# A change to a kernel

A Trainium2 kernel in raw Bass. Each change is traced through the code before it is run; then its result is given, and at the end why.

## The inputs

From the reference program:

~~~python
kernel_name = 'mk_adj_preln_d4_adj_r2_b3a1ae'
~~~

The reference program's inputs, by name, type and shape:

~~~text
x: float32 [16, 512, 64]
adj: float32 [16, 512, 512]
L0_gnn_weight: float32 [4, 1, 64, 64]
L0_gnn_bias: float32 [1, 1, 64]
L1_gnn_enc_w: float32 [64, 128]
L1_gnn_enc_b: float32 [128]
L1_gnn_a1_wv: float32 [128, 128]
L1_gnn_a1_bv: float32 [128]
L1_gnn_a1_wk: float32 [128, 128]
L1_gnn_a1_bk: float32 [128]
L1_gnn_a1_wq: float32 [128, 128]
L1_gnn_a1_bq: float32 [128]
L1_gnn_a2_wv: float32 [128, 128]
L1_gnn_a2_bv: float32 [128]
L1_gnn_a2_wk: float32 [128, 128]
L1_gnn_a2_bk: float32 [128]
L1_gnn_a2_wq: float32 [128, 128]
L1_gnn_a2_bq: float32 [128]
L1_gnn_m_w1: float32 [256, 128]
L1_gnn_m_b1: float32 [128]
L1_gnn_m_w2: float32 [128, 128]
L1_gnn_m_b2: float32 [128]
L1_gnn_m_w3: float32 [128, 64]
L1_gnn_m_b3: float32 [64]
L2_gnn_kernel: float32 [64, 64]
~~~

## The kernel

This version passes the check below. Parts that the changes do not touch are left out, as marked.

~~~python
from contextlib import ExitStack
import numpy as np
import concourse.bass as bass
from concourse import mybir
F32 = mybir.dt.float32
F32R = mybir.dt.float32r
BF16 = mybir.dt.bfloat16
ALU = mybir.AluOpType
ACT = mybir.ActivationFunctionType
P = 128
SLOTS = 3
EPS = 1e-5
NEG = 9000000000000000.0
# ... lines 14 to 39 stand in the diff
        self.n = SLOTS * turn + off
        self.slot = off % SLOTS
        self.round = turn + off // SLOTS
class Chain:
# ... lines 44 to 47 left out
    def add(self, ins):
        ins.then_inc(self.sem, 1)
        self.made += 1
        assert self.made <= self.per
    def so_far(self):
        return self.base + self.made
    def end(self):
        assert self.made == self.per, (self.made, self.per)
def graph_layers(nc, x, adj, cheb_w, cheb_b, enc_w, enc_b, att_w, att_b, w1, b1, w2, b2, w3, b3,
                 gcn_w, out):
    B, N, C = x.shape
    H = enc_w.shape[1]
    K = cheb_w.shape[0]
    RB = N // P
# ... lines 62 to 65 left out
    with ExitStack() as ctx:
        def sb(name, shape, dt=F32):
            return ctx.enter_context(nc.sbuf_tensor(name, shape, dt))
        def sem(name):
            return ctx.enter_context(nc.semaphore(name))
        ident = sb("ident", [P, P])
        ones_bf = sb("ones_bf", [P, P], BF16)
# ... lines 73 to 80 left out
        att_ws = [[sb(f"att_w{a}{k}", [H, H]) for k in range(3)] for a in range(2)]
        w1_s = sb("w1_s", [H, 2, H])
        w2_s = sb("w2_s", [H, H])
        w3_s = sb("w3_s", [H, C])
        gcn_ws = sb("gcn_ws", [C, C])
        enc_bs = sb("enc_bs", [H, 1])
        kq_bs = [[None] + [sb(f"kq_b{a}{k}", [H, 1]) for k in (1, 2)] for a in range(2)]
        b1_s = sb("b1_s", [H, 1])
        b2_s = sb("b2_s", [H, 1])
# ... lines 90 to 96 stand in the diff
        at_lo = [sb(f"at_lo{s}", [P, RB, N], F32R) for s in range(SLOTS)]
        x_in = [sb(f"x_in{s}", [P, RB, C]) for s in range(SLOTS)]
        x_b = sb("x_b", [P, RB, C])
        x1 = [sb(f"x1_{s}", [P, RB, C]) for s in range(SLOTS)]
# ... lines 101 to 109 stand in the diff
        d_m2 = sb("d_m2", [P, RB])
        d_neg = sb("d_neg", [P, RB])
        d_root = sb("d_root", [P, RB])
        stats = {t: sb(f"stats_{t}", [P, RB, 6]) for t in ("pre", "post")}
        meanvar = {t: sb(f"meanvar_{t}", [P, RB, 2]) for t in ("pre", "post")}
        vareps = {t: sb(f"vareps_{t}", [P, RB]) for t in ("pre", "post")}
        rstd = {t: sb(f"rstd_{t}", [P, RB]) for t in ("pre", "post")}
        centred = {t: sb(f"centred_{t}", [P, RB, C]) for t in ("pre", "post")}
        h_nat = {"pre": sb("h_nat_pre", [P, RB, 2, C]), "post": sb("h_nat_post", [P, RB, C])}
        h_t = {"pre": sb("h_t_pre", [P, N], F32R), "post": sb("h_t_post", [C, N])}
        u_pair = {t: sb(f"u_pair_{t}", [P, RB, 2, C], F32R) for t in ("pre", "post")}
        y_t = {t: sb(f"y_t_{t}", [P, N]) for t in ("pre", "post")}
# ... lines 122 to 124 left out
        e2 = sb("e2", [P, RB, C])
        e1 = sb("e1", [P, RB, C])
# ... lines 127 to 134 stand in the diff
        probs = negz
        total = sb("total", [P, RB])
        inv_total = sb("inv_total", [P, RB])
        pt_hi = sb("pt_hi", [P, RB, N], F32R)
        pt_lo = sb("pt_lo", [P, RB, N], F32R)
        inv_row = sb("inv_row", [P, N])
        z1_t = sb("z1_t", [P, N])
        z2_t = sb("z2_t", [P, N])
        x2 = sb("x2", [P, RB, C])
# ... lines 144 to 153 stand in the diff
        weights_split = sem("weights_split")
        a_loaded = [sem(f"a_loaded{s}") for s in range(SLOTS)]
        x_loaded = [sem(f"x_loaded{s}") for s in range(SLOTS)]
        out_sent = [sem(f"out_sent{s}") for s in range(SLOTS)]
        at_ready = sem("at_ready")
        ht_ready = {t: sem(f"ht_ready_{t}") for t in ("pre", "post")}
        cheb_ready = sem("cheb_ready")
        y_ready = {t: sem(f"y_ready_{t}") for t in ("pre", "post")}
        prop_ready = sem("prop_ready")
        enc_ready = sem("enc_ready")
        qk_ready = sem("qk_ready")
        v_ready = sem("v_ready")
        scores_ready = sem("scores_ready")
        pt_ready = sem("pt_ready")
# ... lines 168 to 170 left out
        gcn_ready = sem("gcn_ready")
        last_ready = sem("last_ready")
        rowsums = sem("rowsums")
        at_copied = sem("at_copied")
        ht_copied = {t: sem(f"ht_copied_{t}") for t in ("pre", "post")}
        y_copied = {t: sem(f"y_copied_{t}") for t in ("pre", "post")}
        h1_done = sem("h1_done")
        qkv_done = sem("qkv_done")
        probs_done = sem("probs_done")
        pt_copied = sem("pt_copied")
        inv_copied = sem("inv_copied")
        z_done = sem("z_done")
        var_ready = {t: sem(f"var_ready_{t}") for t in ("pre", "post")}
        h_ready = {t: sem(f"h_ready_{t}") for t in ("pre", "post")}
        at_split = sem("at_split")
        ht_split = sem("ht_split")
        u_split = {t: sem(f"u_split_{t}") for t in ("pre", "post")}
        pt_split = sem("pt_split")
# ... lines 189 to 192 left out
        biased = sem("biased")
        inv_done = sem("inv_done")
        attended = sem("attended")
        x2_done = sem("x2_done")
# ... lines 197 to 199 left out
        dve_pre = Chain(sem("dve_pre"), 2 * 6 + 9 + 3)
        dve_post = Chain(sem("dve_post"), 2 * 5 + 3 + 2)
        gate_done = sem("gate_done")
        xb_done = sem("xb_done")
        x1b_done = sem("x1b_done")
        dinv_done = sem("dinv_done")
# ... lines 206 to 211 stand in the diff
            return per_channel.unsqueeze(1).to_broadcast([P, RB, C])
        def rows(ps):
            return ps[:, 0:RB * C].rearrange("p (i c) -> p i c", c=C)
        def cheb_part(k):
            return pre_ps[:, :, :].rearrange("p a (i k c) -> p (a i) k c", i=RB // 2, c=C)[:, :, k, :]
        def walk(engine, steps, chains=None):
            chains = chains or {}
# ... lines 219 to 226 stand in the diff
                for name in ORDER[engine]:
                    g = graphs[stage_of[name]]
                    if g is not None:
                        steps[stage_of[name]][name](g)
                for stage, chain in chains.items():
# ... lines 232 to 241 stand in the diff
            one(Graph(0, 2), Graph(0, 1), Graph(0, 0))
            with eng.Fori(0, (B - 4) // SLOTS) as turn:
                for u in range(2, 2 + SLOTS):
# ... lines 245 to 296 left out
        def _(pool):
            gp = nc.gpsimd
            gp.memset(ident[:], 0.0).then_inc(consts_done, 1)
            gp.memset(ones_bf[:], 1.0).then_inc(consts_done, 1)
            gp.memset(nhalf[:], -0.5).then_inc(consts_done, 1)
            for a in range(2):
                gp.memset(bv_rows[a][:], 0.0).then_inc(consts_done, 1)
# ... lines 304 to 307 left out
            gp.tensor_tensor(fold[:], ident[:, 0:C], ident[:, C:P], ALU.add).then_inc(consts_done, 1)
            pool.wait_ge(weights_in, 16 * n_small)
            def scale_norm(t, k):
                def f(g):
                    pool.wait_ge(var_ready[t], 2 * g.n + k + 1)
                    gp.tensor_tensor(rstd[t][:], vareps[t][:], nhalf[:, 0:RB], ALU.pow)\
                        .then_inc(rstd_done[t], 1)
                    src = {"pre": (x_in[g.slot], x1[g.slot]), "post": (x2, x3)}[t][k]
                    gp.tensor_tensor(centred[t][:], src[:], meanvar[t][:, :, 0:1].to_broadcast([P, RB, C]),
                                     ALU.subtract).then_inc(rstd_done[t], 1)
# ... lines 318 to 324 stand in the diff
            def inverse_roots(g):
                pool.wait_ge(rowsums, 4 * g.n + 4)
# ... lines 327 to 334 left out
                pool_pre.add(gp.tensor_scalar(d_neg[:], d[:, 0:RB], -1.0, None, ALU.mult))
                pool_pre.add(gp.tensor_tensor(d_root[:], d[:, 0:RB], rs[:, 0:RB], ALU.mult))
# ... lines 337 to 351 stand in the diff
                split(k_t, k_hi, k_lo, g, a, 1)
            def values(g, a):
                split(v_n, v_hi, v_lo, g, a, 2)
            def add_mlp_bias(g):
                pool.wait_ge(x1_done, g.n + 1)
                gp.tensor_tensor(x1b[g.slot][:], x1[g.slot][:], over_rows(b3_s[:]), ALU.add)\
                    .then_inc(x1b_done, 1)
            rounds(pool, walk("gpsimd", {
# ... lines 360 to 367 stand in the diff
            sc = nc.scalar
            act.wait_ge(weights_in, 16 * n_small)
# ... lines 370 to 374 left out
                return f
            def row_sum(i):
# ... lines 377 to 385 stand in the diff
                return f
            def copy_ht(t, k, per, ps):
                def f(g):
                    act.wait_ge(ht_ready[t], per * g.n + k + 1)
                    sc.activation(h_t[t][:], ps, ACT.Copy).then_inc(ht_copied[t], 1)
                return f
            def copy_y(t, k, per, ps):
                def f(g):
                    act.wait_ge(y_ready[t], per * g.n + k + 1)
                    sc.activation(y_t[t][:], ps, ACT.Copy).then_inc(y_copied[t], 1)
# ... lines 396 to 415 stand in the diff
                return f
            def copy_pt(i):
# ... lines 418 to 429 stand in the diff
                    sc.activation(to[:], ps[:], ACT.Relu, bias=bias[:]).then_inc(z_done, 1)
                return f
            rounds(act, walk("scalar", {
                "pre": {"copy_at0": copy_at(0), "row_sum0": row_sum(0), "copy_at1": copy_at(1),
# ... lines 434 to 436 left out
                        "cheb_copy3": copy_y("pre", 0, 3, pre_ps[:, 0, :]),
                        "cheb_copy2": copy_y("pre", 1, 3, pre_ps[:, 0, :]),
# ... lines 439 to 452 stand in the diff
            ve = nc.vector
# ... lines 454 to 493 left out
            def norm_apply(t, chain, g, k):
# ... lines 495 to 498 left out
                if t == "post":
                    one.then_inc(h_ready[t], 1)
# ... lines 501 to 503 left out
                ve.tensor_copy(h_nat[t][:, :, 1, :], to).then_inc(h_ready[t], 1)
# ... lines 505 to 511 left out
            def split_ht(g, k):
                dve.wait_ge(ht_copied["pre"], 2 * g.n + k + 1)
                ve.tensor_tensor(h_t["pre"][C:P, :], pre_ps[C:P, 0, :],
                                 h_t["pre"][C:P, :].bitcast(F32), ALU.subtract).then_inc(ht_split, 1)
            def split_u(t, chain, u):
                chain.add(ve.tensor_copy(u_pair[t][:, :, 0, :], u[:]))
                dve.wait_ge(chain.sem, chain.so_far())
                ve.tensor_tensor(u_pair[t][:, :, 1, :], u[:], u_pair[t][:, :, 0, :].bitcast(F32),
                                 ALU.subtract).then_inc(u_split[t], 1)
            def stats_cheb(g):
# ... lines 522 to 528 stand in the diff
                d = over_blocks(dinv[g.slot][:, 0:RB])
                dve.wait_ge(cheb_ready, g.n + 1)
                dve.wait_ge(dinv_done, g.n + 1)
                ve.tensor_tensor(c3[:], cheb_part(3), d, ALU.mult).then_inc(cheb_taken, 1)
                ve.tensor_tensor(e2[:], cheb_part(2), d, ALU.mult).then_inc(cheb_taken, 1)
                ve.tensor_tensor(e1[:], cheb_part(1), d, ALU.mult).then_inc(cheb_taken, 1)
                dve.wait_ge(xb_done, g.n + 1)
                ve.tensor_tensor(f0[:], cheb_part(0), x_b[:], ALU.add).then_inc(cheb_taken, 1)
# ... lines 537 to 540 left out
            def cheb_fold3(g):
                dve.wait_ge(prop_ready, 3 * g.n + 1)
                dve_pre.add(ve.tensor_tensor(tmp[:], rows(pre_ps[:, 1, :]), over_blocks(d_m2[:]), ALU.mult))
                dve.wait_ge(dve_pre.sem, dve_pre.so_far())
                ve.tensor_tensor(c2[:], tmp[:], e2[:], ALU.add).then_inc(c_ready, 1)
# ... lines 546 to 548 left out
            def cheb_fold2(g):
                dve.wait_ge(prop_ready, 3 * g.n + 2)
                dve_pre.add(ve.tensor_tensor(tmp[:], rows(pre_ps[:, 1, :]), over_blocks(d_m2[:]), ALU.mult))
                dve.wait_ge(dve_pre.sem, dve_pre.so_far())
                ve.tensor_tensor(c1[:], tmp[:], e1[:], ALU.add).then_inc(c_ready, 1)
# ... lines 554 to 556 left out
                dve.wait_ge(dve_pre.sem, dve_pre.so_far())
                dve_pre.add(ve.tensor_tensor(tmp[:], tmp[:], over_blocks(d_root[:]), ALU.mult))
                dve.wait_ge(dve_pre.sem, dve_pre.so_far())
                dve.wait_ge(cheb_taken, 4 * g.n + 4)
                dve_pre.add(ve.tensor_tensor(f0[:], f0[:], tmp[:], ALU.add))
            def cheb_fold1(g):
                dve.wait_ge(prop_ready, 3 * g.n + 3)
                dve.wait_ge(dve_pre.sem, dve_pre.so_far())
                dve_pre.add(ve.tensor_tensor(tmp[:], rows(pre_ps[:, 1, :]), over_blocks(d_neg[:]), ALU.mult))
                dve.wait_ge(dve_pre.sem, dve_pre.so_far())
                ve.tensor_tensor(x1[g.slot][:], tmp[:], f0[:], ALU.add).then_inc(x1_done, 1)
            def stats_enc(g):
# ... lines 569 to 572 left out
            def mask(i):
                return lambda g, a: mask_rows(g, a, i)
# ... lines 575 to 585 stand in the diff
                                        ALU.add, ALU.min, negmax[:, i:i + 1]).then_inc(biased, 1)
            def split_pt(i):
                return lambda g, a: split_rows(g, a, i)
# ... lines 589 to 608 stand in the diff
            def gcn_norm(g):
# ... lines 610 to 623 stand in the diff
                ve.scalar_tensor_tensor(x3[:], s2[:], 0.0, x2[:], ALU.max, ALU.add).then_inc(x3_done, 1)
            def stats_last(g):
                dve.wait_ge(x3_done, g.n + 1)
                norm_stats("post", dve_post, g, 1, x3)
            def last_norm(g):
                norm_apply("post", dve_post, g, 1)
                dve.wait_ge(h_ready["post"], 2 * g.n + 2)
# ... lines 631 to 642 stand in the diff
                        "split_at1": split_at(1), "split_at2": split_at(2), "split_at3": split_at(3),
                        "cheb_ht": lambda g: split_ht(g, 0), "cheb_weights": cheb_weights,
# ... lines 645 to 657 stand in the diff
            pe.wait_ge(consts_done, 7)
            pe.wait_ge(weights_split, 4)
            pe.wait_ge(weights_in, 16 * n_small)
            pe.wait_ge(bias_rows, n_bias_rows)
# ... lines 662 to 668 stand in the diff
                    for i in range(RB):
                        mm = te.transpose(pre_ps[:, j % 2, i * P:(i + 1) * P],
                                          a_nat[g.slot][:, i, j * P:(j + 1) * P], ident[:])
                    mm.then_inc(at_ready, 1)
                return f
            def turn_h(t, ready, bank):
                times = 2 if t == "pre" else 1
                pe.wait_ge(h_ready[t], ready)
                hold(pe)
                for i in range(RB):
                    src = h_nat[t][:, i, :, :].rearrange("p a c -> p (a c)") \
                        if times == 2 else h_nat[t][:, i, :]
                    mm = te.transpose(bank[0:times * C, i * P:(i + 1) * P], src, ident[:])
                mm.then_inc(ht_ready[t], 1)
            def cheb_ht(g):
                pe.wait_ge(at_split, 4 * g.n + 3)
                turn_h("pre", 2 * g.n + 1, pre_ps[:, 0, :])
            def cheb_weights(g):
# ... lines 687 to 696 left out
            def propagate(t, g, ready, bank):
                pe.wait_ge(u_split[t], ready)
                for j in range(RB):
                    for at in (at_hi, at_lo):
                        mm = te.matmul(bank, u_pair[t][:, j, :, :].rearrange("p a c -> p (a c)"),
                                       at[g.slot][:, j, :],
                                       start=(j == 0 and at is at_hi), stop=(j == RB - 1 and at is at_lo))
                mm.then_inc(y_ready[t], 1)
            def fold_up(t, ready, bank):
                pe.wait_ge(y_copied[t], ready)
                for i in range(RB):
                    mm = te.matmul(bank[:, i * C:(i + 1) * C], y_t[t][:, i * P:(i + 1) * P], fold[:],
                                   start=True, stop=True)
                return mm
            def cheb_prop3(g):
# ... lines 712 to 715 left out
            def cheb_fold(k):
                return lambda g: fold_up("pre", 3 * g.n + k, pre_ps[:, 1, :]).then_inc(prop_ready, 1)
            def enc_ht(g):
                turn_h("pre", 2 * g.n + 2, pre_ps[:, 0, :])
            def encode(g):
                pe.wait_ge(ht_split, 2 * g.n + 2)
                te.matmul(pre_ps[:, 1, :], enc_hi[:], h_t["pre"][:], start=True, stop=False)
# ... lines 723 to 776 stand in the diff
                pe.wait_ge(qkv_split, 6 * g.n + 3 * a + 3)
# ... lines 778 to 822 stand in the diff
                        "cheb_prop3": cheb_prop3, "cheb_fold3": cheb_fold(1),
# ... lines 824 to 834 stand in the diff
_INS = ["x", "adj", "L0_gnn_weight", "L0_gnn_bias", "L1_gnn_enc_w", "L1_gnn_enc_b",
# ... lines 836 to 860 left out
~~~

## The check

Each version is built for the chip and then run in the instruction-level simulator with its race detector on. The run must end, and the outputs must be finite and agree with the reference within bounds. A version can fail by a data race, a semaphore race, a deadlock, NaN or inf, wrong values, a read of memory that it has not written, or a refusal by the build. The simulator fills memory that was never written with NaN and refuses most reads of bytes that still belong to an earlier tile.

## Change 1, to the kernel above

~~~diff
--- before.py
+++ after.py
@@ -14,26 +14,26 @@
 TINY = float(np.finfo(np.float32).tiny)
 ORDER = {
     "tensor": """
-        queries_keys.1 mlp1 values.1 turn_a0 scores0.1 turn_a1 mlp2 scores1.1 scores2.1 mlp3 turn0.1
-        scores3.1 turn1.1 turn_a2 turn2.1 gcn_ht turn_a3 turn3.1 gcn_weights spread_inv.1 attend.1
-        gcn_prop queries_keys.2 values.2 cheb_ht scores0.2 scores1.2 cheb_weights cheb_prop3
-        gcn_fold scores2.2 turn0.2 cheb_fold3 cheb_prop2 scores3.2 turn1.2 cheb_fold2 cheb_prop1
-        last_prop turn2.2 cheb_fold1 turn3.2 spread_inv.2 enc_ht last_fold encode attend.2""".split(),
+        queries.1 scores0.2 scores1.2 keys.1 turn_a0 scores2.2 turn_a1 turn0.2 values.1 scores3.2
+        turn1.2 turn2.2 turn_a2 turn3.2 spread_inv.2 attend.2 turn_a3 scores0.1 scores1.1 mlp1 mlp2
+        scores2.1 turn0.1 mlp3 cheb_ht scores3.1 cheb_weights turn1.1 cheb_prop3 gcn_ht gcn_weights
+        turn2.1 cheb_fold3 cheb_prop2 gcn_prop turn3.1 spread_inv.1 cheb_fold2 gcn_fold cheb_prop1
+        attend.1 cheb_fold1 queries.2 keys.2 last_prop values.2 enc_ht last_fold encode""".split(),
     "scalar": """
-        queries_keys.1 mlp1 values.1 mlp2 copy_at0 exp0.1 exp1.1 copy_pt0.1 row_sum0 copy_at1 exp2.1
-        copy_pt1.1 row_sum1 copy_at2 exp3.1 gcn_ht copy_pt2.1 row_sum2 copy_at3 copy_pt3.1
-        copy_inv.1 row_sum3 queries_keys.2 values.2 gcn_copy cheb_ht exp0.2 cheb_copy3 exp1.2
-        copy_pt0.2 cheb_copy2 exp2.2 copy_pt1.2 cheb_copy1 exp3.2 copy_pt2.2 last_copy enc_ht
-        copy_pt3.2 copy_inv.2 encode""".split(),
+        queries.1 keys.1 exp0.2 values.1 copy_at0 exp1.2 copy_pt0.2 row_sum0 copy_at1 exp2.2
+        copy_pt1.2 exp3.2 copy_pt2.2 row_sum1 copy_at2 copy_pt3.2 copy_inv.2 row_sum2 mlp1 copy_at3
+        exp0.1 mlp2 row_sum3 exp1.1 copy_pt0.1 cheb_ht exp2.1 copy_pt1.1 gcn_ht cheb_copy3 exp3.1
+        copy_pt2.1 cheb_copy2 gcn_copy copy_pt3.1 copy_inv.1 cheb_copy1 queries.2 keys.2 last_copy
+        values.2 enc_ht encode""".split(),
     "vector": """
-        stats_cheb norm_cheb mask0.1 split_at0 mask1.1 mlp3 mask2.1 stats_gcn split_at1 split_pt0.1
-        norm_gcn mask3.1 split_pt1.1 split_at2 split_pt2.1 invert.1 gcn_weights split_pt3.1
-        split_at3 attend.1 cheb_ht cheb_weights mask0.2 gcn_fold mask1.2 cheb_fold3 stats_last
-        mask2.2 split_pt0.2 cheb_fold2 norm_last mask3.2 split_pt1.2 cheb_fold1 stats_enc
-        split_pt2.2 invert.2 norm_enc enc_ht last_fold split_pt3.2 attend.2""".split(),
+        stats_cheb norm_cheb mask0.2 mask1.2 mask2.2 split_at0 split_pt0.2 mask3.2 split_at1
+        split_pt1.2 split_pt2.2 invert.2 split_at2 split_pt3.2 attend.2 mask0.1 split_at3 mask1.1
+        mlp3 stats_gcn mask2.1 cheb_ht split_pt0.1 norm_gcn cheb_weights mask3.1 split_pt1.1
+        gcn_weights cheb_fold3 split_pt2.1 invert.1 cheb_fold2 gcn_fold split_pt3.1 attend.1
+        stats_last cheb_fold1 norm_last stats_enc norm_enc enc_ht last_fold""".split(),
     "gpsimd": """
-        mask_bias split_qk.1 norm_cheb split_v.1 add_cheb_bias norm_gcn split_qk.2 inverse_roots
-        split_v.2 norm_last norm_enc add_mlp_bias""".split(),
+        mask_bias.2 norm_cheb split_qk.1 split_v.1 add_cheb_bias mask_bias.1 inverse_roots norm_gcn
+        norm_last norm_enc split_qk.2 add_mlp_bias split_v.2""".split(),
 }
 class Graph:
     def __init__(self, turn, off):
@@ -90,7 +90,6 @@
         cheb_bs = sb("cheb_bs", [P, C])
         b3_s = sb("b3_s", [P, C])
         bv_f = [sb(f"bv_f{a}", [P, H]) for a in range(2)]
-        bv_r = [sb(f"bv_r{a}", [P, H]) for a in range(2)]
         bv_rows = [sb(f"bv_rows{a}", [P, RB, H], BF16) for a in range(2)]
         a_nat = [sb(f"a_nat{s}", [P, RB, N]) for s in range(SLOTS)]
         at_hi = [sb(f"at_hi{s}", [P, RB, N], F32R) for s in range(SLOTS)]
@@ -101,9 +100,7 @@
         x1b = [sb(f"x1b_{s}", [P, RB, C]) for s in range(SLOTS)]
         rs = sb("rs", [P, 2 * RB])
         dinv = [sb(f"dinv{s}", [P, 2 * RB]) for s in range(SLOTS)]
-        h1_t = [sb(f"h1_t{s}", [P, N]) for s in range(SLOTS)]
         h2_t = [sb(f"h2_t{s}", [P, N]) for s in range(SLOTS)]
-        h3_t = [sb(f"h3_t{s}", [P, N]) for s in range(SLOTS)]
         x_out = [sb(f"x_out{s}", [P, RB, C]) for s in range(SLOTS)]
         junk = sb("junk", [P, N], BF16)
         positive = sb("positive", [P, RB])
@@ -127,8 +124,11 @@
         f0 = sb("f0", [P, RB, C])
         tmp = sb("tmp", [P, RB, C])
         q_t, k_t, v_n = (sb(n, [P, N]) for n in ("q_t", "k_t", "v_n"))
-        q_hi, k_hi, v_hi = (sb(n, [P, N], F32R) for n in ("q_hi", "k_hi", "v_hi"))
-        q_lo, k_lo, v_lo = (sb(n, [P, N], F32R) for n in ("q_lo", "k_lo", "v_lo"))
+        q_hi, k_hi, v_hi, q_lo, k_lo, v_lo = (
+            [sb(f"{n}{a}", [P, N], F32R) for a in range(2)]
+            for n in ("q_hi", "k_hi", "v_hi", "q_lo", "k_lo", "v_lo"))
+        h1_t = sb("h1_t", [P, N])
+        h3_t = sb("h3_t", [P, N])
         gate = sb("gate", [P, RB, N])
         negz = sb("negz", [P, RB, N])
         negmax = sb("negmax", [P, RB])
@@ -144,10 +144,14 @@
         x3 = sb("x3", [P, RB, C])
         u2 = sb("u2", [P, RB, C])
         s2 = sb("s2", [P, RB, C])
-        last = sb("last", [P, RB, C])
-        att_ps = [ctx.enter_context(nc.psum_tensor(f"att_ps{k}", [P, N], F32)) for k in range(4)]
+        last = s2
+        def bank(name):
+            return ctx.enter_context(nc.psum_tensor(name, [P, N], F32))
+        score_ps = [bank(f"score_ps{k}") for k in range(2)]
+        turn_ps = [bank(f"turn_ps{k}") for k in range(2)]
+        qkv_ps = bank("qkv_ps")
+        post_ps = bank("post_ps")
         pre_ps = ctx.enter_context(nc.psum_tensor("pre_ps", [P, 2, N], F32))
-        post_ps = [ctx.enter_context(nc.psum_tensor(f"post_ps{k}", [P, N], F32)) for k in range(2)]
         weights_in = sem("weights_in")
         consts_done = sem("consts_done")
         bias_rows = sem("bias_rows")
@@ -206,6 +210,8 @@
         qkv_split = sem("qkv_split")
         rstd_done = {t: sem(f"rstd_done_{t}") for t in ("pre", "post")}
         pool_pre = Chain(sem("pool_pre"), 7)
+        def follows(g, a=0):
+            return not isinstance(g.n, int) or g.n > 0 or a > 0
         def over_blocks(per_row):
             return per_row.unsqueeze(2).to_broadcast([P, RB, C])
         def over_rows(per_channel):
@@ -219,8 +225,8 @@
             stage_of = {name: stage for stage, own in steps.items() for name in own}
             for own in steps.values():
                 assert [n for n in ORDER[engine] if n in own] == list(own), (engine, list(own))
-            def one(g_pre, g_att, g_post):
-                graphs = {"pre": g_pre, "att": g_att, "post": g_post}
+            def one(g_pre, g_mid, g_end):
+                graphs = {"pre": g_pre, "mid": g_mid, "end": g_end}
                 for stage, chain in chains.items():
                     if graphs[stage] is not None:
                         chain.begin(graphs[stage])
@@ -232,10 +238,10 @@
                     if graphs[stage] is not None:
                         chain.end()
             return one
-        def layers(**steps):
-            def bind(f, a):
+        def layer(a, **steps):
+            def bind(f):
                 return lambda g: f(g, a)
-            return {f"{name}.{a + 1}": bind(f, a) for a in range(2) for name, f in steps.items()}
+            return {f"{name}.{a + 1}": bind(f) for name, f in steps.items()}
         def rounds(eng, one):
             one(Graph(0, 0), None, None)
             one(Graph(0, 1), Graph(0, 0), None)
@@ -318,7 +324,7 @@
                 return f
             def add_cheb_bias(g):
                 pool.wait_ge(x_loaded[g.slot], 16 * (g.round + 1))
-                if not isinstance(g.n, int) or g.n > 0:
+                if follows(g):
                     pool.wait_ge(x1_done, g.n)
                 gp.tensor_tensor(x_b[:], x_in[g.slot][:], over_rows(cheb_bs[:]), ALU.add)\
                     .then_inc(xb_done, 1)
@@ -337,15 +343,15 @@
                 pool_pre.add(gp.tensor_scalar(d_m2[:], d[:, 0:RB], -2.0, None, ALU.mult))
                 pool.wait_ge(pool_pre.sem, pool_pre.so_far())
                 gp.tensor_tensor(d_m2[:], d_m2[:], d[:, 0:RB], ALU.mult).then_inc(dinv_done, 1)
-            def mask_bias(g):
-                if not isinstance(g.n, int) or g.n > 0:
-                    pool.wait_ge(biased, 8 * g.n)
+            def mask_bias(g, a):
+                if follows(g, a):
+                    pool.wait_ge(biased, 8 * g.n + 4 * a)
                     hold(pool)
                 gp.tensor_scalar(gate[:], a_nat[g.slot][:], -1.0, NEG, ALU.add, ALU.mult)\
                     .then_inc(gate_done, 1)
             def split(whole, high, low, g, a, k):
                 pool.wait_ge(qkv_done, 12 * g.n + 6 * a + 2 * k + 2)
-                gp.tensor_tensor(low[:], whole[:], high[:].bitcast(F32), ALU.subtract)\
+                gp.tensor_tensor(low[a][:], whole[:], high[a][:].bitcast(F32), ALU.subtract)\
                     .then_inc(qkv_split, 1)
             def queries_keys(g, a):
                 split(q_t, q_hi, q_lo, g, a, 0)
@@ -360,8 +366,10 @@
                 "pre": {"norm_cheb": scale_norm("pre", 0), "add_cheb_bias": add_cheb_bias,
                         "inverse_roots": inverse_roots, "norm_enc": scale_norm("pre", 1),
                         "add_mlp_bias": add_mlp_bias},
-                "att": {"mask_bias": mask_bias, **layers(split_qk=queries_keys, split_v=values)},
-                "post": {"norm_gcn": scale_norm("post", 0), "norm_last": scale_norm("post", 1)},
+                "mid": {**layer(0, split_qk=queries_keys, split_v=values, mask_bias=mask_bias),
+                        **layer(1, split_qk=queries_keys, split_v=values)},
+                "end": {**layer(1, mask_bias=mask_bias),
+                        "norm_gcn": scale_norm("post", 0), "norm_last": scale_norm("post", 1)},
             }, {"pre": pool_pre}))
         @block.scalar
         def _(act):
@@ -377,9 +385,9 @@
                 def f(g):
                     if i == 0:
                         act.wait_ge(a_loaded[g.slot], 16 * (g.round + 1))
-                        if not isinstance(g.n, int) or g.n > 0:
+                        if follows(g):
                             act.wait_ge(dinv_done, g.n)
-                    if i or not isinstance(g.n, int) or g.n > 0:
+                    if i or follows(g):
                         act.wait_ge(rowsums, 4 * g.n + i)
                     sc.activation(junk[:], a_nat[g.slot][:, i, :], ACT.Copy,
                                   accum_out=rs[:, i:i + 1]).then_inc(rowsums, 1)
@@ -396,20 +404,28 @@
                 return f
             def encode(g):
                 act.wait_ge(enc_ready, g.n + 1)
-                sc.activation(h1_t[g.slot][:], pre_ps[:, 1, :], ACT.Tanh, bias=enc_bs[:])\
+                if follows(g):
+                    act.wait_ge(v_ready, 2 * g.n - 1)
+                sc.activation(h1_t[:], pre_ps[:, 1, :], ACT.Tanh, bias=enc_bs[:])\
                     .then_inc(h1_done, 1)
-            def queries_keys(g, a):
-                for k, (whole, high, which) in enumerate(((q_t, q_hi, 2), (k_t, k_hi, 1))):
-                    act.wait_ge(qk_ready, 4 * g.n + 2 * a + k + 1)
-                    for to in (high, whole):
-                        sc.activation(to[:], att_ps[k][:], ACT.Tanh, bias=kq_bs[a][which][:])\
-                            .then_inc(qkv_done, 1)
+            def take(g, a, k, whole, high, bias):
+                for n, to in enumerate((high[a], whole)):
+                    if n and follows(g, a):
+                        act.wait_ge(qkv_split, 6 * g.n + 3 * a + k - 2)
+                    sc.activation(to[:], qkv_ps[:], ACT.Tanh, **bias).then_inc(qkv_done, 1)
+            def queries(g, a):
+                act.wait_ge(qk_ready, 4 * g.n + 2 * a + 1)
+                take(g, a, 0, q_t, q_hi, {"bias": kq_bs[a][2][:]})
+            def keys(g, a):
+                act.wait_ge(qk_ready, 4 * g.n + 2 * a + 2)
+                take(g, a, 1, k_t, k_hi, {"bias": kq_bs[a][1][:]})
             def values(g, a):
                 act.wait_ge(v_ready, 2 * g.n + a + 1)
-                for to in (v_hi, v_n):
-                    sc.activation(to[:], att_ps[2][:], ACT.Tanh).then_inc(qkv_done, 1)
+                take(g, a, 2, v_n, v_hi, {})
             def exponent(i):
                 def f(g, a):
+                    if i == 0 and follows(g, a):
+                        act.wait_ge(inv_done, 2 * g.n + a)
                     act.wait_ge(biased, 8 * g.n + 4 * a + i + 1)
                     sc.activation(probs[:, i, :], negz[:, i, :], ACT.Exp, bias=negmax[:, i:i + 1],
                                   scale=-1.0, accum_out=total[:, i:i + 1]).then_inc(probs_done, 1)
@@ -418,12 +434,12 @@
                 def f(g, a):
                     act.wait_ge(pt_ready, 8 * g.n + 4 * a + i + 1)
                     sc.activation(pt_hi[:, :, i * P:(i + 1) * P],
-                                  att_ps[2 + i % 2][:].rearrange("p (j n) -> p j n", n=P), ACT.Copy)\
+                                  turn_ps[i % 2][:].rearrange("p (j n) -> p j n", n=P), ACT.Copy)\
                         .then_inc(pt_copied, 1)
                 return f
             def copy_inv(g, a):
                 act.wait_ge(inv_ready, 2 * g.n + a + 1)
-                sc.activation(inv_row[:], att_ps[1][:], ACT.Copy).then_inc(inv_copied, 1)
+                sc.activation(inv_row[:], turn_ps[1][:], ACT.Copy).then_inc(inv_copied, 1)
             def mlp(k, to, ps, bias):
                 def f(g):
                     act.wait_ge(mlp_ready, 3 * g.n + k + 1)
@@ -439,14 +455,18 @@
                         "cheb_copy1": copy_y("pre", 2, 3, pre_ps[:, 0, :]),
                         "enc_ht": copy_ht("pre", 1, 2, pre_ps[:, 0, :]),
                         "encode": encode},
-                "att": layers(queries_keys=queries_keys, values=values, exp0=exponent(0),
-                              exp1=exponent(1), copy_pt0=copy_pt(0), exp2=exponent(2),
-                              copy_pt1=copy_pt(1), exp3=exponent(3), copy_pt2=copy_pt(2),
-                              copy_pt3=copy_pt(3), copy_inv=copy_inv),
-                "post": {"mlp1": mlp(0, z1_t, post_ps[0], b1_s), "mlp2": mlp(1, z2_t, post_ps[1], b2_s),
-                         "gcn_ht": copy_ht("post", 0, 1, post_ps[1][0:C, :]),
-                         "gcn_copy": copy_y("post", 0, 2, post_ps[1][:]),
-                         "last_copy": copy_y("post", 1, 2, post_ps[1][:])},
+                "mid": {**layer(0, queries=queries, keys=keys, values=values, exp0=exponent(0),
+                                exp1=exponent(1), copy_pt0=copy_pt(0), exp2=exponent(2),
+                                copy_pt1=copy_pt(1), exp3=exponent(3), copy_pt2=copy_pt(2),
+                                copy_pt3=copy_pt(3), copy_inv=copy_inv),
+                        **layer(1, queries=queries, keys=keys, values=values)},
+                "end": {**layer(1, exp0=exponent(0), exp1=exponent(1), copy_pt0=copy_pt(0),
+                                exp2=exponent(2), copy_pt1=copy_pt(1), exp3=exponent(3),
+                                copy_pt2=copy_pt(2), copy_pt3=copy_pt(3), copy_inv=copy_inv),
+                        "mlp1": mlp(0, z1_t, post_ps, b1_s), "mlp2": mlp(1, z2_t, post_ps, b2_s),
+                        "gcn_ht": copy_ht("post", 0, 1, post_ps[0:C, :]),
+                        "gcn_copy": copy_y("post", 0, 2, post_ps[:]),
+                        "last_copy": copy_y("post", 1, 2, post_ps[:])},
             }))
         @block.vector
         def _(dve):
@@ -522,7 +542,7 @@
                 dve.wait_ge(x_loaded[g.slot], 16 * (g.round + 1))
                 norm_stats("pre", dve_pre, g, 0, x_in[g.slot])
             def cheb_norm(g):
-                if not isinstance(g.n, int) or g.n > 0:
+                if follows(g):
                     dve.wait_ge(ht_ready["pre"], 2 * g.n)
                 norm_apply("pre", dve_pre, g, 0)
             def cheb_weights(g):
@@ -575,11 +595,13 @@
             def mask_rows(g, a, i):
                 n = 4 * a + i
                 s = g.slot
+                if follows(g, a):
+                    dve.wait_ge(pt_ready, 8 * g.n + n - 3)
                 dve.wait_ge(scores_ready, 8 * g.n + n + 1)
-                ve.tensor_tensor(negz[:, i, :], att_ps[i % 2][:], a_nat[s][:, i, :], ALU.mult)\
+                ve.tensor_tensor(negz[:, i, :], score_ps[i % 2][:], a_nat[s][:, i, :], ALU.mult)\
                     .then_inc(masked, 1)
-                if n == 0:
-                    dve.wait_ge(gate_done, g.n + 1)
+                if i == 0:
+                    dve.wait_ge(gate_done, 2 * g.n + a + 1)
                 dve.wait_ge(masked, 8 * g.n + n + 1)
                 hold(dve)
                 ve.tensor_tensor_reduce(negz[:, i, :], negz[:, i, :], gate[:, i, :], -1.0, 3.0e38,
@@ -589,20 +611,20 @@
             def split_rows(g, a, i):
                 dve.wait_ge(pt_copied, 8 * g.n + 4 * a + i + 1)
                 part = slice(i * P, (i + 1) * P)
-                ve.tensor_tensor(pt_lo[:, :, part], att_ps[2 + i % 2][:].rearrange("p (j n) -> p j n", n=P),
+                ve.tensor_tensor(pt_lo[:, :, part], turn_ps[i % 2][:].rearrange("p (j n) -> p j n", n=P),
                                  pt_hi[:, :, part].bitcast(F32), ALU.subtract).then_inc(pt_split, 1)
             def invert(g, a):
                 dve.wait_ge(probs_done, 8 * g.n + 4 * a + 4)
                 ve.reciprocal(inv_total[:], total[:]).then_inc(inv_done, 1)
             def attend(g, a):
-                to = (h2_t, h3_t)[a][g.slot]
+                to = h3_t if a else h2_t[g.slot]
                 dve.wait_ge(inv_copied, 2 * g.n + a + 1)
                 dve.wait_ge(pv_ready, 2 * g.n + a + 1)
-                ve.tensor_tensor(to[:], att_ps[0][:], inv_row[:], ALU.mult).then_inc(attended, 1)
+                ve.tensor_tensor(to[:], turn_ps[0][:], inv_row[:], ALU.mult).then_inc(attended, 1)
             def mlp3(g):
                 dve.wait_ge(mlp_ready, 3 * g.n + 3)
                 dve.wait_ge(x1b_done, g.n + 1)
-                ve.tensor_tensor(x2[:], rows(post_ps[0][:]), x1b[g.slot][:], ALU.add).then_inc(x2_done, 1)
+                ve.tensor_tensor(x2[:], rows(post_ps[:]), x1b[g.slot][:], ALU.add).then_inc(x2_done, 1)
             def stats_gcn(g):
                 dve.wait_ge(x2_done, g.n + 1)
                 norm_stats("post", dve_post, g, 0, x2)
@@ -610,14 +632,14 @@
                 norm_apply("post", dve_post, g, 0)
             def gcn_weights(g):
                 dve.wait_ge(gcn_ready, 2 * g.n + 1)
-                ve.tensor_tensor(u2[:], rows(post_ps[0][:]), over_blocks(dinv[g.slot][:, RB:]), ALU.mult)\
+                ve.tensor_tensor(u2[:], rows(post_ps[:]), over_blocks(dinv[g.slot][:, RB:]), ALU.mult)\
                     .then_inc(u2_done, 1)
                 dve.wait_ge(u2_done, g.n + 1)
                 split_u("post", dve_post, u2)
             def gcn_fold(g):
                 dve.wait_ge(gcn_ready, 2 * g.n + 2)
                 dve.wait_ge(u2_done, g.n + 1)
-                dve_post.add(ve.tensor_tensor(s2[:], rows(post_ps[0][:]), u2[:], ALU.add))
+                dve_post.add(ve.tensor_tensor(s2[:], rows(post_ps[:]), u2[:], ALU.add))
                 dve.wait_ge(dve_post.sem, dve_post.so_far())
                 dve_post.add(ve.tensor_tensor(s2[:], s2[:], over_blocks(dinv[g.slot][:, RB:]), ALU.mult))
                 dve.wait_ge(dve_post.sem, dve_post.so_far())
@@ -631,12 +653,12 @@
                 split_u("post", dve_post, h_nat["post"])
             def last_fold(g):
                 dve.wait_ge(last_ready, g.n + 1)
-                dve_post.add(ve.scalar_tensor_tensor(last[:], rows(post_ps[0][:]), 0.5, x3[:],
+                dve_post.add(ve.scalar_tensor_tensor(last[:], rows(post_ps[:]), 0.5, x3[:],
                                                      ALU.is_gt, ALU.add))
                 dve.wait_ge(dve_post.sem, dve_post.so_far())
                 if not isinstance(g.n, int) or g.n >= SLOTS:
                     dve.wait_ge(out_sent[g.slot], 16 * g.round)
-                ve.scalar_tensor_tensor(x_out[g.slot][:], rows(post_ps[0][:]), 0.0, last[:],
+                ve.scalar_tensor_tensor(x_out[g.slot][:], rows(post_ps[:]), 0.0, last[:],
                                         ALU.mult, ALU.add).then_inc(out_done, 1)
             rounds(dve, walk("vector", {
                 "pre": {"stats_cheb": stats_cheb, "norm_cheb": cheb_norm, "split_at0": split_at(0),
@@ -645,13 +667,16 @@
                         "cheb_fold3": cheb_fold3, "cheb_fold2": cheb_fold2, "cheb_fold1": cheb_fold1,
                         "stats_enc": stats_enc, "norm_enc": enc_norm,
                         "enc_ht": lambda g: split_ht(g, 1)},
-                "att": layers(mask0=mask(0), mask1=mask(1), mask2=mask(2), split_pt0=split_pt(0),
-                              mask3=mask(3), split_pt1=split_pt(1), split_pt2=split_pt(2),
-                              invert=invert, split_pt3=split_pt(3), attend=attend),
-                "post": {"mlp3": mlp3, "stats_gcn": stats_gcn, "norm_gcn": gcn_norm,
+                "mid": layer(0, mask0=mask(0), mask1=mask(1), mask2=mask(2), split_pt0=split_pt(0),
+                             mask3=mask(3), split_pt1=split_pt(1), split_pt2=split_pt(2),
+                             invert=invert, split_pt3=split_pt(3), attend=attend),
+                "end": {**layer(1, mask0=mask(0), mask1=mask(1), mask2=mask(2), split_pt0=split_pt(0),
+                                mask3=mask(3), split_pt1=split_pt(1), split_pt2=split_pt(2),
+                                invert=invert, split_pt3=split_pt(3), attend=attend),
+                        "mlp3": mlp3, "stats_gcn": stats_gcn, "norm_gcn": gcn_norm,
                          "gcn_weights": gcn_weights, "gcn_fold": gcn_fold,
                          "stats_last": stats_last, "norm_last": last_norm, "last_fold": last_fold},
-            }, {"pre": dve_pre, "post": dve_post}))
+            }, {"pre": dve_pre, "end": dve_post}))
         @block.tensor
         def _(pe):
             te = nc.tensor
@@ -662,7 +687,7 @@
             def turn_a(j):
                 def f(g):
                     pe.wait_ge(a_loaded[g.slot], 16 * (g.round + 1))
-                    if j == 0 and (not isinstance(g.n, int) or g.n > 0):
+                    if j == 0 and follows(g):
                         pe.wait_ge(h1_done, g.n)
                     if j >= 2:
                         pe.wait_ge(at_split, 4 * g.n + j - 1)
@@ -723,54 +748,61 @@
                 te.matmul(pre_ps[:, 1, :], enc_lo[:], h_t["pre"][:], start=False, stop=True)\
                     .then_inc(enc_ready, 1)
             def source(g, a):
-                return (h1_t, h2_t)[a][g.slot]
-            def queries_keys(g, a):
+                return h2_t[g.slot] if a else h1_t
+            def queries(g, a):
                 if a == 0:
                     pe.wait_ge(h1_done, g.n + 1)
-                    if not isinstance(g.n, int) or g.n > 0:
-                        pe.wait_ge(attended, 2 * g.n)
                 else:
                     pe.wait_ge(attended, 2 * g.n + 1)
-                for k, which in enumerate((2, 1)):
-                    te.matmul(att_ps[k][:], att_ws[a][which][:], source(g, a)[:],
-                              start=True, stop=True).then_inc(qk_ready, 1)
+                if follows(g, a):
+                    pe.wait_ge(qkv_done, 12 * g.n + 6 * a)
+                te.matmul(qkv_ps[:], att_ws[a][2][:], source(g, a)[:], start=True, stop=True)\
+                    .then_inc(qk_ready, 1)
+            def keys(g, a):
+                pe.wait_ge(qkv_done, 12 * g.n + 6 * a + 2)
+                te.matmul(qkv_ps[:], att_ws[a][1][:], source(g, a)[:], start=True, stop=True)\
+                    .then_inc(qk_ready, 1)
             def values(g, a):
-                te.matmul(att_ps[2][:], ones_bf[:, :],
+                pe.wait_ge(qkv_done, 12 * g.n + 6 * a + 4)
+                te.matmul(qkv_ps[:], ones_bf[:, :],
                           bv_rows[a][:].rearrange("p i h -> p (i h)"), start=True, stop=False,
                           skip_group_check=True)
                 for i in range(RB):
-                    mm = te.matmul(att_ps[2][:, i * P:(i + 1) * P],
+                    mm = te.matmul(qkv_ps[:, i * P:(i + 1) * P],
                                    source(g, a)[:, i * P:(i + 1) * P], att_ws[a][0][:],
                                    start=False, stop=(i == RB - 1), skip_group_check=True)
                 mm.then_inc(v_ready, 1)
             def scores(i):
                 return lambda g, a: scores_rows(g, a, i)
             def scores_rows(g, a, i):
-                if i < 2:
-                    pe.wait_ge(qkv_split, 6 * g.n + 3 * a + 2)
-                else:
+                if i >= 2 or follows(g, a):
                     pe.wait_ge(masked, 8 * g.n + 4 * a + i - 1)
                 part = slice(i * P, (i + 1) * P)
-                te.matmul(att_ps[i % 2][:], q_hi[:, part], k_hi[:], start=True, stop=False)
-                te.matmul(att_ps[i % 2][:], q_hi[:, part], k_lo[:], start=False, stop=False)
-                te.matmul(att_ps[i % 2][:], q_lo[:, part], k_hi[:], start=False, stop=True)\
+                if i == 0:
+                    pe.wait_ge(qkv_done, 12 * g.n + 6 * a + 3)
+                te.matmul(score_ps[i % 2][:], q_hi[a][:, part], k_hi[a][:], start=True, stop=False)
+                if i == 0:
+                    pe.wait_ge(qkv_split, 6 * g.n + 3 * a + 2)
+                te.matmul(score_ps[i % 2][:], q_hi[a][:, part], k_lo[a][:], start=False, stop=False)
+                te.matmul(score_ps[i % 2][:], q_lo[a][:, part], k_hi[a][:], start=False, stop=True)\
                     .then_inc(scores_ready, 1)
             def turn_probs(i):
                 return lambda g, a: turn_rows(g, a, i)
             def turn_rows(g, a, i):
                 pe.wait_ge(probs_done, 8 * g.n + 4 * a + i + 1)
-                if i == 0:
-                    pe.wait_ge(qkv_done, 12 * g.n + 6 * a + 6)
+                if i == 0 and follows(g, a):
+                    pe.wait_ge(attended, 2 * g.n + a)
                 if i >= 2:
                     pe.wait_ge(pt_split, 8 * g.n + 4 * a + i - 1)
                 for j in range(RB):
-                    mm = te.transpose(att_ps[2 + i % 2][:, j * P:(j + 1) * P],
+                    mm = te.transpose(turn_ps[i % 2][:, j * P:(j + 1) * P],
                                       probs[:, i, j * P:(j + 1) * P], ident[:])
                 mm.then_inc(pt_ready, 1)
             def spread_inv(g, a):
                 pe.wait_ge(inv_done, 2 * g.n + a + 1)
+                pe.wait_ge(pt_split, 8 * g.n + 4 * a + 4)
                 for i in range(RB):
-                    mm = te.transpose(att_ps[1][:, i * P:(i + 1) * P],
+                    mm = te.transpose(turn_ps[1][:, i * P:(i + 1) * P],
                                       inv_total[:, i:i + 1].to_broadcast([P, P]), ident[:])
                 mm.then_inc(inv_ready, 1)
             def attend(g, a):
@@ -778,45 +810,45 @@
                 pe.wait_ge(pt_split, 8 * g.n + 4 * a + 4)
                 for j in range(RB):
                     part = slice(j * P, (j + 1) * P)
-                    te.matmul(att_ps[0][:], v_hi[:, part], pt_hi[:, j, :], start=(j == 0), stop=False)
-                    te.matmul(att_ps[0][:], v_hi[:, part], pt_lo[:, j, :], start=False, stop=False)
-                    mm = te.matmul(att_ps[0][:], v_lo[:, part], pt_hi[:, j, :],
+                    te.matmul(turn_ps[0][:], v_hi[a][:, part], pt_hi[:, j, :], start=(j == 0), stop=False)
+                    te.matmul(turn_ps[0][:], v_hi[a][:, part], pt_lo[:, j, :], start=False, stop=False)
+                    mm = te.matmul(turn_ps[0][:], v_lo[a][:, part], pt_hi[:, j, :],
                                    start=False, stop=(j == RB - 1))
                 mm.then_inc(pv_ready, 1)
             def mlp1(g):
                 pe.wait_ge(attended, 2 * g.n + 2)
-                if not isinstance(g.n, int) or g.n > 0:
+                if follows(g):
                     pe.wait_ge(out_done, g.n)
-                te.matmul(post_ps[0][:], w1_s[:, 0, :], h2_t[g.slot][:], start=True, stop=False)
-                te.matmul(post_ps[0][:], w1_s[:, 1, :], h3_t[g.slot][:], start=False, stop=True)\
+                te.matmul(post_ps[:], w1_s[:, 0, :], h2_t[g.slot][:], start=True, stop=False)
+                te.matmul(post_ps[:], w1_s[:, 1, :], h3_t[:], start=False, stop=True)\
                     .then_inc(mlp_ready, 1)
             def mlp2(g):
                 pe.wait_ge(z_done, 2 * g.n + 1)
-                te.matmul(post_ps[1][:], w2_s[:], z1_t[:], start=True, stop=True)\
+                te.matmul(post_ps[:], w2_s[:], z1_t[:], start=True, stop=True)\
                     .then_inc(mlp_ready, 1)
             def mlp3(g):
                 pe.wait_ge(z_done, 2 * g.n + 2)
                 for i in range(RB):
-                    mm = te.matmul(post_ps[0][:, i * C:(i + 1) * C], z2_t[:, i * P:(i + 1) * P],
+                    mm = te.matmul(post_ps[:, i * C:(i + 1) * C], z2_t[:, i * P:(i + 1) * P],
                                    w3_s[:], start=True, stop=True)
                 mm.then_inc(mlp_ready, 1)
             def gcn_ht(g):
-                turn_h("post", 2 * g.n + 1, post_ps[1])
+                turn_h("post", 2 * g.n + 1, post_ps)
             def gcn_weights(g):
                 pe.wait_ge(ht_copied["post"], g.n + 1)
                 for i in range(RB):
-                    mm = te.matmul(post_ps[0][:, i * C:(i + 1) * C],
+                    mm = te.matmul(post_ps[:, i * C:(i + 1) * C],
                                    h_t["post"][:, i * P:(i + 1) * P], gcn_ws[:],
                                    start=True, stop=True)
                 mm.then_inc(gcn_ready, 1)
             def gcn_prop(g):
-                propagate("post", g, 2 * g.n + 1, post_ps[1][:])
+                propagate("post", g, 2 * g.n + 1, post_ps[:])
             def gcn_fold(g):
-                fold_up("post", 2 * g.n + 1, post_ps[0]).then_inc(gcn_ready, 1)
+                fold_up("post", 2 * g.n + 1, post_ps).then_inc(gcn_ready, 1)
             def last_prop(g):
-                propagate("post", g, 2 * g.n + 2, post_ps[1][:])
+                propagate("post", g, 2 * g.n + 2, post_ps[:])
             def last_fold(g):
-                fold_up("post", 2 * g.n + 2, post_ps[0]).then_inc(last_ready, 1)
+                fold_up("post", 2 * g.n + 2, post_ps).then_inc(last_ready, 1)
             rounds(pe, walk("tensor", {
                 "pre": {"turn_a0": turn_a(0), "turn_a1": turn_a(1), "turn_a2": turn_a(2),
                         "turn_a3": turn_a(3), "cheb_ht": cheb_ht, "cheb_weights": cheb_weights,
@@ -824,11 +856,16 @@
                         "cheb_prop2": cheb_prop(2), "cheb_fold2": cheb_fold(2),
                         "cheb_prop1": cheb_prop(3), "cheb_fold1": cheb_fold(3),
                         "enc_ht": enc_ht, "encode": encode},
-                "att": layers(queries_keys=queries_keys, values=values, scores0=scores(0),
-                              scores1=scores(1), scores2=scores(2), turn0=turn_probs(0),
-                              scores3=scores(3), turn1=turn_probs(1), turn2=turn_probs(2),
-                              turn3=turn_probs(3), spread_inv=spread_inv, attend=attend),
-                "post": {"mlp1": mlp1, "mlp2": mlp2, "mlp3": mlp3, "gcn_ht": gcn_ht,
+                "mid": {**layer(0, queries=queries, keys=keys, values=values, scores0=scores(0),
+                                scores1=scores(1), scores2=scores(2), turn0=turn_probs(0),
+                                scores3=scores(3), turn1=turn_probs(1), turn2=turn_probs(2),
+                                turn3=turn_probs(3), spread_inv=spread_inv, attend=attend),
+                        **layer(1, queries=queries, keys=keys, values=values)},
+                "end": {**layer(1, scores0=scores(0), scores1=scores(1), scores2=scores(2),
+                                turn0=turn_probs(0), scores3=scores(3), turn1=turn_probs(1),
+                                turn2=turn_probs(2), turn3=turn_probs(3), spread_inv=spread_inv,
+                                attend=attend),
+                        "mlp1": mlp1, "mlp2": mlp2, "mlp3": mlp3, "gcn_ht": gcn_ht,
                          "gcn_weights": gcn_weights, "gcn_prop": gcn_prop, "gcn_fold": gcn_fold,
                          "last_prop": last_prop, "last_fold": last_fold},
             }))
~~~

### Trace

1. The diff, hunk by hunk.
- `ORDER`: new per-engine sequences; `queries_keys` splits into `queries` and `keys`; `mask_bias` is per layer.
- Buffers: `bv_r` goes; `h1_t` and `h3_t` become single; the q/k/v hi and lo buffers become pairs indexed by `a`; `last = s2`.
- PSUM: `score_ps` x2, `turn_ps` x2, `qkv_ps`, `post_ps`, and `pre_ps` with two banks.
- Helpers: `follows`, `one(g_pre, g_mid, g_end)`, `layer(a, ...)`.
- gpsimd: `mask_bias` waits on `biased`; `split` writes `low[a]`.
- scalar: `encode` waits on `v_ready`; `take` waits on `qkv_split`; `exp0` waits on `inv_done`; new banks.
- vector: `mask_rows` waits on `pt_ready` and on `gate_done` at `2n+a+1`; new banks.
- tensor: new `qkv_done`, `masked` and `attended` waits; `spread_inv` gains `pt_split >= 8n+4a+4`.

2. PSUM count: 2 + 2 + 1 + 1 + 2 = 8 banks of 2 KiB, which is exactly the size of PSUM. SBUF with N=512, H=128, C=64: six more 2 KiB buffers add 12 KiB; `h1_t` and `h3_t` drop from six to two, saving 8 KiB; `bv_r` and `last` save 1 KiB each. The net growth is 2 KiB. The full total needs unprinted allocations and cannot be formed. Whether unprinted lines still name `bv_r` cannot be seen either.

3. Does the `walk` assertion hold? Tensor "end" filtered from `ORDER`: scores0.2, scores1.2, scores2.2, turn0.2, scores3.2, turn1.2, turn2.2, turn3.2, spread_inv.2, attend.2, mlp1, mlp2, mlp3, gcn_ht, gcn_weights, gcn_prop, gcn_fold, last_prop, last_fold. The dict has the same order. gpsimd "mid" gives split_qk.1, split_v.1, mask_bias.1, split_qk.2, split_v.2 in both. The scalar and vector lists match as well.

4. `qkv_ps` has one bank for three products. `keys` waits for `12n+6a+2` and `values` for `12n+6a+4`, so both ACT reads of the earlier product are done. The next `queries` waits for `12n+6a`. `q_t` is shared by the layers: for n=0, a=1, k=0 `take` waits for `qkv_split >= 1`, the split of layer 0's queries, so the overwrite is ordered.

5. `score_ps`: at i=0 the wait is `masked >= 8n+4a-1`, the third mask of the previous layer and the last reader of bank 0. At i=1 it is `8n+4a`, the fourth. `negz` row i is overwritten after `pt_ready >= 8n+4a+i-3`, the previous layer's transpose of that row. Both counts are exact.

6. `h1_t`: `encode` of graph 1 waits for `v_ready >= 1`, the layer 0 values of graph 0, the last reader on an in-order matmul stream. `h3_t`: attend.2 of the next graph waits for `pv_ready`, issued on PE after mlp1. `s2` under the name `last` is written after the `x3_done` wait, and the next `gcn_fold` comes after mlp1's `out_done` wait.

7. `post_ps`: mlp1, mlp2, mlp3, gcn_ht, gcn_weights, gcn_prop, gcn_fold, last_prop and last_fold each wait for a semaphore that follows the previous reader (`z_done`, `h_ready`, `ht_copied`, `u_split`, `y_copied`, `out_done`). No overlap there.

8. `turn_ps`: `turn0` waits for `attended >= 2n+a`, which follows `inv_copied`, so both banks are free. `spread_inv` writes `turn_ps[1]`, last read by split_pt3, and the new `pt_split >= 8n+4a+4` protects that. The protection makes PE wait for DVE's split_pt3, so both queues must allow it.

9. Second call in `rounds`: pre = graph 1, mid = graph 0, end = None. The end names drop out. Remaining tails:
- PE: turn2.1, cheb_fold3, cheb_prop2, turn3.1, spread_inv.1, cheb_fold2, cheb_prop1, attend.1.
- DVE: cheb_fold3, split_pt2.1, invert.1, cheb_fold2, split_pt3.1, attend.1.

Can PE pass spread_inv.1? It waits for `inv_done >= 1`, given by invert.1, then for `pt_split >= 4`. Before split_pt3.1 the count is 3.

10. What holds split_pt3.1? It stands behind `cheb_fold2` in the DVE stream, whose first line is `dve.wait_ge(prop_ready, 3 * g.n + 2)`: with n=1, `prop_ready >= 5`. Graph 0 supplied 3 and PE's cheb_fold3 of graph 1 the fourth. The fifth comes from PE's `cheb_fold2`, `fold_up(...).then_inc(prop_ready, 1)`, placed after spread_inv.1.

11. Can anything bypass this? Each engine has its own instruction stream and its own program counter, as the Trainium skill's architecture page says, and a wait stops the stream. Its TensorE page allows only LDWEIGHTS to be pulled ahead of matmuls; matmuls stay in program order. `prop_ready` has no other printed increment, and `pt_split` is raised only by `split_rows`. ACT's copy_pt3.1 can finish after turn3.1 but raises only `pt_copied`.

12. Is the same cycle present in layer 2? DVE there runs invert.2, split_at2, split_pt3.2; `split_at2` needs copy_at2, fed by turn_a2, which PE issues before spread_inv.2. That side is free. Only the `.1` side closes a ring: PE spread_inv.1 → DVE split_pt3.1 → DVE cheb_fold2 → PE cheb_fold2 → PE spread_inv.1.

13. Weighing: the ring depends on no timing and is met in the second call, before any output of graph 0 exists. The buffer and bank counts checked above close; the SBUF total and the unprinted use of `bv_r` stay unknown and do not carry the verdict. The forecast is a deadlock between PE at spread_inv.1 (`pt_split` at 3, wanted 4) and DVE at cheb_fold2 (`prop_ready` at 4, wanted 5).

Verdict before the run: it deadlocks (chance of passing: 3 in 100).

### Result

The version deadlocked.

~~~text
DeadlockException: Deadlock detected!
simulate(): machine quiescent with 61 timeline(s) still parked — deadlock:
  core 0 I-1841: parked on SemWait { wait: SyncWait { sync_type: semaphore, id: 119, ant_name: Some("prop_ready"), wait_mode: sem_ge_imm, wait_value: Some(5), wait_reg: None }, receive_overhead_ns: 7 }
  core 0 I-253: parked on SemWait { wait: SyncWait { sync_type: semaphore, id: 142, ant_name: Some("var_ready_pre"), wait_mode: sem_ge_imm, wait_value: Some(4), wait_reg: None }, receive_overhead_ns: 35 }
[cut]
~~~

## Trying a fix

Steps 9 to 12 hold: I-1841, waiting for `prop_ready` at 5, is DVE's `cheb_fold2`. The second line, `var_ready_pre` at 4, is Pool's wait downstream. From the third call `gcn_fold`, also ahead of `split_pt3.1`, closes the same ring through `gcn_ready`; `split_pt3.1` must precede both folds.

~~~diff
--- before.py
+++ after.py
@@ -30,5 +30,5 @@
         split_pt1.2 split_pt2.2 invert.2 split_at2 split_pt3.2 attend.2 mask0.1 split_at3 mask1.1
         mlp3 stats_gcn mask2.1 cheb_ht split_pt0.1 norm_gcn cheb_weights mask3.1 split_pt1.1
-        gcn_weights cheb_fold3 split_pt2.1 invert.1 cheb_fold2 gcn_fold split_pt3.1 attend.1
+        gcn_weights cheb_fold3 split_pt2.1 invert.1 split_pt3.1 cheb_fold2 gcn_fold attend.1
         stats_last cheb_fold1 norm_last stats_enc norm_enc enc_ht last_fold""".split(),
     "gpsimd": """
~~~

`split_pt3.1` needs only `copy_pt3.1`, fed by `turn3.1`, which PE issues before `spread_inv.1`; the ACT copies ahead of it need only `cheb_prop2` and `gcn_prop`, also earlier. `pt_split` then reaches 4 and PE goes on to both folds. The walk order of "mid" is unchanged, and no count or buffer changes. The left-out loader waits for `a_nat`, now read one call later, could hide a second fault; that risk is modest. Chance of passing: 87 in 100.

The patched version passed the check.

The run confirms that moving `split_pt3.1` alone ends the ring in every call; it was simulated, not run on a chip. It cures the fault and keeps the new wait and banks. DVE's two folds now stand behind `split_pt3.1`; PE's own folds already stood behind `spread_inv.1`, which waits for it. "`split_pt3.1` must precede both folds" is too strong: PE's `spread_inv.1` could move behind its folds instead. "need only `cheb_prop2` and `gcn_prop`" omits `copy_pt2.1`, which needs the earlier `turn2.1`. The `a_nat` loader risk guessed at left-out lines.

## Why change 1 failed

A wait may be right and its place in the order lists wrong. The added `pt_split` wait is needed, since `turn_ps[1]` now carries both `turn3` and the inverse row.

Before the change the inverse row went to `att_ps[1]`, a scores bank, so `spread_inv` waited for `inv_done` alone. PE's `attend.1` did wait for `split_pt3.1` ahead of PE's folds, but the old vector list had `split_pt3.1` ahead of its own folds. In the new lists `attend.1` stands behind PE's `cheb_fold2` and `gcn_fold`, so it is the wait added to `spread_inv` that closes the ring.

The deciding rule is in the code's wait counts plus the Trainium skill's architecture page: each engine runs its own stream. With the failing orders no timing satisfies both waits, so a chip would be expected to hang too.

The trace in hindsight. The forecast was right, and steps 9 and 10 decided it. Step 2 assumed N, H and C, and left the SBUF total and any use of `bv_r` in left-out lines open. The failing version was built and simulated, so neither stopped it. Step 12 called the layer 2 side free; the first run stopped before any layer 2 scores, but the patched version left that side's order unchanged and passed.

To carry over. When an engine's stream gains a wait on another engine's progress, or either order list changes around such a wait, look in that other engine's order list for what stands before the awaited step. Check that none of it needs something the waiting engine issues later, in each call, those of the pipeline's fill and those of the full loop.
